# Three-stage tile ordering for the expert tail, with earlier loading and split storing of the second-to-last batch

A Trainium2 kernel in raw Bass, reviewed for correctness before it was run.

## The reference

~~~python
import numpy as np
import jax
import jax.numpy as jnp
def _softmax(x, axis=-1):
    return jax.nn.softmax(x, axis=axis)
def _gelu(x):
    return jax.nn.gelu(x, approximate=True)
def _silu(x):
    return jax.nn.silu(x)
def _sigmoid(x):
    return jax.nn.sigmoid(x)
def _layernorm(x, axis=-1, eps=1e-05):
    m = jnp.mean(x, axis=axis, keepdims=True)
    v = jnp.var(x, axis=axis, keepdims=True)
    return (x - m) / jnp.sqrt(v + eps)
def _scatter_add(tgt, idx, src, axis=0):
    return tgt.at[idx].add(src)
def _segment_sum(src, seg, n):
    return jax.ops.segment_sum(src, seg, n)
kernel_name = 'mk_seq_postln_d1_jaxref_r8_d602ba'
def setup_inputs(seed: int=0):
    np.random.seed(seed)
    _w = jnp.asarray
    def _L0_attn_setup():
        import jax, jax.numpy as jnp
        import numpy as np
        DIM = 128
        N_HEADS = 16
        B, T = (2, 256)
        key = jax.random.key(seed)
        ks = jax.random.split(key, 9)
        s = 1.0 / np.sqrt(DIM)
        return {'x': jax.random.normal(ks[0], (B, T, DIM), dtype=jnp.float32), 'Wq': jax.random.normal(ks[1], (DIM, DIM), dtype=jnp.float32) * s, 'bq': jnp.zeros((DIM,), dtype=jnp.float32), 'Wk': jax.random.normal(ks[2], (DIM, DIM), dtype=jnp.float32) * s, 'bk': jnp.zeros((DIM,), dtype=jnp.float32), 'Wv': jax.random.normal(ks[3], (DIM, DIM), dtype=jnp.float32) * s, 'bv': jnp.zeros((DIM,), dtype=jnp.float32), 'Wo': jax.random.normal(ks[4], (DIM, DIM), dtype=jnp.float32) * s, 'bo': jnp.zeros((DIM,), dtype=jnp.float32)}
    _L0_attn_in = _L0_attn_setup()
    def _L0_ffn_setup():
        import jax, jax.numpy as jnp
        import numpy as np
        B, S, D, E, F = (2, 128, 128, 14, 256)
        key = jax.random.key(seed)
        k0, k1, k2, k3 = jax.random.split(key, 4)
        h = jax.random.normal(k0, (B, S, D), jnp.float32)
        gate_w = jax.random.normal(k1, (E, D), jnp.float32) * 0.02
        w1 = jax.random.normal(k2, (E, D, F), jnp.float32) * (1.0 / np.sqrt(D).astype(np.float32))
        b1 = jnp.zeros((E, F), jnp.float32)
        w2 = jax.random.normal(k3, (E, F, D), jnp.float32) * (1.0 / np.sqrt(F).astype(np.float32))
        b2 = jnp.zeros((E, D), jnp.float32)
        return {'h': h, 'gate_w': gate_w, 'w1': w1, 'b1': b1, 'w2': w2, 'b2': b2}
    _L0_ffn_in = _L0_ffn_setup()
    _d = {'L0_attn_x': _L0_attn_in['x'], 'L0_attn_Wq': _L0_attn_in['Wq'], 'L0_attn_bq': _L0_attn_in['bq'], 'L0_attn_Wk': _L0_attn_in['Wk'], 'L0_attn_bk': _L0_attn_in['bk'], 'L0_attn_Wv': _L0_attn_in['Wv'], 'L0_attn_bv': _L0_attn_in['bv'], 'L0_attn_Wo': _L0_attn_in['Wo'], 'L0_attn_bo': _L0_attn_in['bo'], 'L0_ffn_gate_w': _L0_ffn_in['gate_w'], 'L0_ffn_w1': _L0_ffn_in['w1'], 'L0_ffn_b1': _L0_ffn_in['b1'], 'L0_ffn_w2': _L0_ffn_in['w2'], 'L0_ffn_b2': _L0_ffn_in['b2']}
    _x0 = _d['L0_attn_x']
    _d['L0_attn_x'] = jax.random.normal(jax.random.fold_in(jax.random.key(seed), 1), (8, 512, 128), dtype=_x0.dtype)
    del _x0
    return _d
def reference(L0_attn_x, L0_attn_Wq, L0_attn_bq, L0_attn_Wk, L0_attn_bk, L0_attn_Wv, L0_attn_bv, L0_attn_Wo, L0_attn_bo, L0_ffn_gate_w, L0_ffn_w1, L0_ffn_b1, L0_ffn_w2, L0_ffn_b2):
    def _L0_attn_ref(x, Wq, bq, Wk, bk, Wv, bv, Wo, bo):
        import jax, jax.numpy as jnp
        import numpy as np
        DIM = 128
        N_HEADS = 16
        B, T = (2, 256)
        Bv, Tv, d = x.shape
        n = N_HEADS
        hd = d // n
        Q = x @ Wq.T + bq
        K = x @ Wk.T + bk
        V = x @ Wv.T + bv
        Q = Q.reshape(Bv, Tv, n, hd).transpose(0, 2, 1, 3)
        K = K.reshape(Bv, Tv, n, hd).transpose(0, 2, 1, 3)
        V = V.reshape(Bv, Tv, n, hd).transpose(0, 2, 1, 3)
        scale = 1.0 / jnp.sqrt(jnp.asarray(d, dtype=x.dtype))
        scores = jnp.einsum('bnqd,bnkd->bnqk', Q, K) * scale
        causal = jnp.tril(jnp.ones((Tv, Tv), dtype=bool))
        scores = jnp.where(causal, scores, jnp.asarray(-jnp.inf, dtype=scores.dtype))
        attn = jax.nn.softmax(scores, axis=-1)
        out = jnp.einsum('bnqk,bnkd->bnqd', attn, V)
        out = out.transpose(0, 2, 1, 3).reshape(Bv, Tv, d)
        return out @ Wo.T + bo
    def _L0_ffn_ref(h, gate_w, w1, b1, w2, b2):
        import jax, jax.numpy as jnp
        import numpy as np
        B, S, D, E, F = (2, 128, 128, 14, 256)
        Bb, Ss, Dd = h.shape
        x = h.reshape(Bb * Ss, Dd)
        logits = x @ gate_w.T
        probs = jax.nn.softmax(logits, axis=-1)
        top2_p, top2_i = jax.lax.top_k(probs, 2)
        w = top2_p / jnp.maximum(top2_p.sum(-1, keepdims=True), 1e-10)
        hh = jnp.einsum('nd,edf->nef', x, w1) + b1
        hh = jax.nn.gelu(hh, approximate=False)
        all_out = jnp.einsum('nef,efd->ned', hh, w2) + b2
        n = jnp.arange(x.shape[0])
        out0 = all_out[n, top2_i[:, 0]]
        out1 = all_out[n, top2_i[:, 1]]
        moe_out = w[:, 0:1] * out0 + w[:, 1:2] * out1
        result = jnp.clip(x + moe_out, -100.0, 100.0).reshape(Bb, Ss, Dd)
        return result
    x = L0_attn_x
    x = _layernorm(x + _L0_attn_ref(x, L0_attn_Wq, L0_attn_bq, L0_attn_Wk, L0_attn_bk, L0_attn_Wv, L0_attn_bv, L0_attn_Wo, L0_attn_bo), axis=-1)
    x = _layernorm(x + _L0_ffn_ref(x, L0_ffn_gate_w, L0_ffn_w1, L0_ffn_b1, L0_ffn_w2, L0_ffn_b2), axis=-1)
    return x
_drawn_inputs = setup_inputs
def setup_inputs(seed=0):
    import zlib
    import numpy as np
    out = dict(_drawn_inputs(seed))
    spreads = {'L0_attn_bq': (0.0, 0.63),
     'L0_attn_bk': (0.0, 0.8),
     'L0_attn_bv': (0.0, 0.1),
     'L0_attn_bo': (0.0, 0.1),
     'L0_ffn_b1': (0.0, 0.348),
     'L0_ffn_b2': (0.0, 0.1)}
    factors = {}
    for name, (base, spread) in spreads.items():
        noise = np.random.default_rng([zlib.crc32(name.encode()), seed]).standard_normal(out[name].shape)
        drawn = base * np.exp(spread * noise) if base else spread * noise
        out[name] = jnp.asarray(drawn.astype(out[name].dtype))
    for name, factor in factors.items():
        out[name] = (out[name] * factor).astype(out[name].dtype)
    return out
~~~

## The kernel before

This version passed the check below.

Parts that the change does not touch are left out, as marked.

~~~python
from contextlib import ExitStack
import concourse.bass as bass
from concourse import mybir
ALU = mybir.AluOpType
ACT = mybir.ActivationFunctionType
AX = mybir.AxisListType
F32 = mybir.dt.float32
F32R = mybir.dt.float32r
BF16 = mybir.dt.bfloat16
I32 = mybir.dt.int32
def post_ln_attention_moe(nc, x, xT, WqT, bq, WkT, bk, WvT, bv, WoT, bo, gateT, w1, b1T, w2, b2, out):
    B, T, D = x.shape
    P = 128
    H = 16
    HD = D // H
    NQ = T // P
    NG = H // 4
    E, _, F = w1.shape
    FC = F // P
    NTOK = B * T
    TILES = NTOK // P
    TOPK = 2
    REG = NTOK + P
    ROW = D + 4
    DUMP = E * REG
    STEP = 16
    HLAG, YLAG = 2, 4
    RING = 4
    LOOK = 4
    WR = 8
    ADD_LAG = 4
    B1_AT, W2_AT, B2_AT, WCOLS = F, F + FC, 2 * F + FC, 2 * F + FC + D
    FIN = 4
    LEFT, LINKS = 2, 6
    NT = NTOK * TOPK // P + E - 1
    KNOWN = B - 2
    FULL = 32
    PARTS = 2 * E
    SETTLED = (KNOWN * T * TOPK + E * (P - 1)) // P
    assert FULL <= (KNOWN * T * TOPK - E * (P - 1)) // P
    SCALE = 1.0 / float(D) ** 0.5
    EPS = 1e-5
    NEG = -1e30
    NBANK = 10
    NUNIT = 5
    EB = NQ * E
    with ExitStack() as ctx:
        def sb(name, shape, dt=F32):
            return ctx.enter_context(nc.sbuf_tensor(name, shape, dt))
        def sem(name):
            return ctx.enter_context(nc.semaphore(name))
        dq = nc.dram_tensor("dq", [H, HD, 8, T], BF16).ap()
        dk = nc.dram_tensor("dk", [2, H, HD, 8, T], BF16).ap()
        xs_dram = nc.dram_tensor("xs_dram", [DUMP + P, ROW], F32).ap()
        o_dram = nc.dram_tensor("o_dram", [TOPK * NTOK, D], F32).ap()
# ... lines 56 to 62 left out
        DG = D + E
# ... lines 64 to 72 left out
        PER = NQ * TOPK * D
# ... lines 74 to 85 left out
        TB = T // 32
# ... lines 87 to 141 left out
        PICK = 8
        PICKS = ((0, 1, 2), (0, 2), (0, 4), (0,))
        PICK_OF = {("q", 1): (0, 0), ("q", 2): (1, 3), ("q", 3): (3, 4), ("k", 1): (0, 2), ("k", 2): (2, 1), ("k", 3): (3, 0)}
# ... lines 145 to 165 left out
        psum = ctx.enter_context(nc.psum_tensor("psum", [P, 8, T], F32))
# ... lines 167 to 170 left out
        S = {n: sem(n) for n in """
# ... lines 172 to 186 left out
        ITEMS = ("ot", "q", "k", "va", "vb", "on", "woa", "wob", "rk")
# ... lines 188 to 195 left out
        MISC = {
# ... lines 197 to 199 left out
        PART_STEP = 2
        UNIT_AT = {1: 0, 3: 1, 5: 2, 7: 3, 9: 4}
        STRIP = 32
        TWO = 2 * STRIP
        UNIT_PARTS = ([(7, 0)], [(6, 0), (0, 7 * TWO)], [(5, 0), (1, 6 * TWO)], [(4, 0), (2, 5 * TWO)], [(3, 0)])
        PV_AT = {4: (0,), 8: (1, 3, 2)}
        PV_LAST = {6: (0,), 9: (1, 3, 2)}
        PV_MASKS = {0: 4, 1: 4, 3: 5, 2: 6}
        PV_EXPS = {0: 7, 1: 9, 3: 9, 2: 10}
        OT_AT = (0, 8, -1)
        OT_LAST = (1, 0, -2)
        FOLD_AT = {0: 0, 3: 1, 6: 2}
        SHARED_AT = {(1, 4): "woa", (1, 6): "wob", (3, 9): "rk"}
        STATS_AT = {(1, 5): (0, 1), (1, 7): (2, 3)}
        AGGR_AT = (1, 8)
        LOGITS_AT = (2, 2)
        LN_AT = {(2, 6): (0, 1), (2, 8): (2, 3)}
        TOP_AT = {(2, 4): (0,), (2, 6): (1,), (2, 8): (2,), (3, 1): (3,), (3, 2): (4,), (3, 4): (5,), (3, 6): (6,)}
        RANK_AT = {(0, 1): (0,), (0, 3): (1,), (0, 5): (2,)}
        NTOP = 11
        LAST = {
# ... lines 221 to 228 left out
        TABLE_AT = ((2, 6), (3, 0), (3, 7), (3, 8))
        BIAS_AT = (0, 3)
        IDS_AT = (0, 4)
        OFFSET_AT = (2, 1)
        SCATTER_AT = {(0, 1): (0, 1), (1, 0): (2,), (1, 1): (3,), (2, 0): (4, 5), (2, 1): (6, 7)}
# ... lines 234 to 249 left out
        ORDER = sorted(MISC)
# ... lines 251 to 265 left out
        def lookup(engine, row, top, j):
            at = j if j < FULL else j - FULL
            _, found = nc.values_load_multi_w_load_instructions(
                tile_ei[j >= FULL][row:row + 1, at:at + LOOK], engines=(engine,), min_val=0, max_val=top,
                skip_runtime_bounds_check_because="the table's entries are clamped as they are made")
            return found
# ... lines 272 to 278 left out
        def lags(engine, j):
            return (1, 2) if j < TAIL_STEPS[engine] else (HLAG, YLAG)
        def late(engine, j, n):
            first = j - lags(engine, j)[n]
            return first if j < TAIL_STEPS[engine] or first >= TAIL_STEPS[engine] - (1, 2)[n] else -1
        TAIL = {
            "pe": {(0, 5): (0, 1), (0, 7): (2,), (0, 9): (3,), (1, 0): (4, 5), (1, 4): (6,),
                   (1, 6): (7, 8, 9, 10, 11)},
            "act": {(0, 5): (0, 1, 2, 3), (1, 0): (4, 5), (1, 4): (6, 7, 8), (2, 4): (9, 10), (3, 2): (11,)},
            "dve": {(0, 9): (4,), (1, 1): (5, 6), (1, 5): (7,), (1, 9): (8,), (2, 5): (9,), (2, 9): (10,),
                    (3, 3): (11,), (3, 7): (12,)}}
        DVE_AHEAD = 4
        SPREADS = ((0, 1), (2, 3), (4, 5))
        TAIL_STEPS = {"pe": 12, "act": 12, "dve": 13}
        TABLE_STEP = 13
        TAKE_STEP = 16
        OUT_AHEAD = 4
        OUT_FIRST = 9
        FIRST_STEPS = 17
        TAB_STEPS = 13
        DIAG_FROM = 14
        def tile_live(j, count=NT):
            return 0 <= j < count
        def seg(g, j):
            h = g % 2
            at = {0: h * T, 1: 2 * T + h * T, 3: 2 * T + h * T + 3 * P, 2: 4 * T + h * 2 * P}[j]
            return at, T - P * j
        def pad_rows(eng, engine, first, end):
            eng.wait_ge(S["free_known"], 1)
# ... lines 308 to 314 left out
        def _(sp):
# ... lines 316 to 384 left out
            def load_tiles(first, end):
                for j in range(first, end):
                    if (j - first) % LOOK == 0:
                        found = lookup(mybir.EngineType.SP, 1, DUMP, j)
                    if j >= STEP:
                        sp.wait_ge(y_scattered[j % STEP], 16 * (j // STEP))
                    sp.dma_start(xs[:, j % STEP, :], xs_dram[bass.ds(found[(j - first) % LOOK], P), :]
                                 ).then_inc(xs_loaded[j % STEP], 16)
            def body(b, odd):
                for c in range(NG):
# ... lines 395 to 427 left out
                    if c == 0 and b == B:
                        sp.wait_ge(S["tables_ready"], 1)
                        for parity in range(2):
                            sp.wait_ge(scattered[parity], KNOWN // 2 * NQ * TOPK * 16)
                        load_tiles(0, STEP)
                    if c == 2 and live(b - 1):
# ... lines 434 to 439 left out
            batches(body)
            load_tiles(STEP, STEP + OUT_FIRST)
            pad_rows(sp, mybir.EngineType.SP, 0, E // 2)
            pad_rows(sp, mybir.EngineType.SP, E // 2, E)
            sp.dma_start(xs_dram[DUMP:DUMP + P, :], pad[:]).then_inc(S["padded"], 16)
            load_tiles(STEP + OUT_FIRST, FULL)
            sp.wait_ge(S["padded"], 16 * (E + 1))
            for parity in range(2):
                sp.wait_ge(scattered[parity], B // 2 * NQ * TOPK * 16)
            sp.wait_ge(S["tables_ready"], 2)
            load_tiles(FULL, NT)
            def load_results(q):
                sp.dma_start(fin_o(q).rearrange("p i k d -> p (i k) d"),
                             o_dram[q * T * TOPK:(q + 1) * T * TOPK, :].rearrange("(p r) d -> p r d", p=P)
                             ).then_inc(o_loaded[q], 16)
            def store_results(q, rows):
                sp.dma_start(out[q].rearrange("(i p) d -> p i d", p=P)[:, rows[0]:rows[-1] + 1, :],
                             xr[:, q * T:(q + 1) * T].rearrange("p (i d) -> p i d", i=NQ)[:, rows[0]:rows[-1] + 1, :]
                             ).then_inc(out_stored, 16)
            for n in range(STEP):
                sp.wait_ge(y_scattered[n], 16 * -(-(SETTLED - n) // STEP))
            sp.wait_ge(S["pv_filled"], NG * B)
            for q in range(KNOWN):
                if q >= 2:
                    sp.wait_ge(o_loaded[q - 2], 16)
                load_results(q)
            for n in range(STEP):
                sp.wait_ge(y_scattered[n], 16 * -(-(NT - n) // STEP))
            for q in range(KNOWN, B):
                load_results(q)
            for q in range(B - LEFT):
                sp.wait_ge(S["fin_ready"], NQ * (q + 1))
                store_results(q, range(NQ))
            for half in range(2):
                sp.wait_ge(S["fin_last"], LINKS + 2 * half + 2)
                store_results(B - 1, (2 * half, 2 * half + 1))
                sp.wait_ge(S["fin_ready"], NQ * (B - 2) + 2 * half + 2)
                store_results(B - 2, (2 * half, 2 * half + 1))
            sp.wait_ge(out_stored, 16 * (B + 2))
        @block.gpsimd
        def _(pool):
            pool.memset(ident[:], 0.0).then_inc(S["idents_ready"], 1)
            pool.memset(nident[:], 0.0).then_inc(S["masks_ready"], 1)
            pool.memset(picks, 0.0).then_inc(S["picks_ready"], 1)
            pool.memset(k_ones[:], 0.0).then_inc(S["picks_ready"], 1)
            pool.wait_ge(S["masks_ready"], 1)
            pool.affine_select(out=nident[:], in_=nident[:], compare_op=ALU.not_equal, fill=-1.0, base=0,
                               pattern=[[-1, P]], channel_multiplier=1).then_inc(S["masks_ready"], 1)
            done_picks = 2
            for n, rows in enumerate(PICKS):
# ... lines 490 to 527 left out
            def reciprocal_spread(b):
                pool.wait_ge(S["aggr_ready"], NQ * (b + 1))
                pool.tensor_scalar(vpe[:], mv[:, :, 1], EPS, None, ALU.add).then_inc(S["vpe_ready"], 1)
                pool.tensor_scalar(moff[:], mv[:, :, 0], -1.0, None, ALU.mult).then_inc(S["moff_link"], 1)
                pool.wait_ge(S["vpe_ready"], b + 1)
                pool.tensor_tensor(rstd[:], vpe[:], mhalf[:], ALU.pow).then_inc(S["rstd_ready"], 1)
# ... lines 534 to 536 left out
            def body(b, odd):
                for c in range(NG):
                    if live(b):
                        n = (b * NG + c) * NBANK
                        for p in range(2):
# ... lines 542 to 544 left out
                            for upto, view in () if last_group(b, c) else (
                                    (4, pr[:, 0:4 * T].rearrange("p (n t) -> p n t", t=T)[:, :, 0:P]),
                                    (4, pr[:, 2 * T:4 * T].rearrange("p (n t) -> p n t", t=T)[:, :, 3 * P:4 * P]),
                                    (5, pr[:, 4 * T:5 * T].rearrange("p (n t) -> p n t", t=2 * P)[:, :, 0:P])):
                                pool.wait_ge(S["exp_done"], n + 5 * p + upto)
                                pool.affine_select(out=view, in_=view, compare_op=ALU.is_ge, fill=0.0, base=0,
                                                   pattern=[[0, view.shape[1]], [1, P]], channel_multiplier=-1
# ... lines 552 to 570 left out
            def add_bias(b):
                pool.wait_ge(S["x_loaded"], 16 * (b + 1))
                if not (b == 0):
                    pool.wait_ge(drained["wob"], b)
                else:
                    pool.wait_ge(S["bo_folded"], 1)
                pool.wait_ge(drained["vb"], b + 1)
                pool.tensor_tensor(xbo[:], xb[:], bo_bc[:].unsqueeze(1).to_broadcast([P, NQ, DG]),
                                   ALU.add).then_inc(S["xbo_ready"], 1)
            def place_ids(b, odd):
# ... lines 581 to 587 left out
                pool.wait_ge(S["x1_ids"], TOPK * (b + 1))
                pool.tensor_scalar(slot[:], slot[:], float(T * TOPK), None, ALU.add).then_inc(S["slot_ready"], 1)
            def send_rows(b, c, p, odd):
                at = LAST["scatter"] if closing(b) else SCATTER_AT
# ... lines 592 to 603 left out
            def put_out(first, end):
                for j in range(first, end):
                    u = j % STEP
                    pool.wait_ge(S["y_copied"], j + 1)
                    pool.indirect_dma_start(
                        o_dram, bass.IndirectOffsetOnAxis(xs[:, u, D:D + 1].bitcast(I32), 0), y_sb[:, u, :], None,
                        bounds_check=TOPK * NTOK - 1, oob_is_err=False).then_inc(y_scattered[u], 16)
            batches(body)
            put_out(OUT_FIRST, NT)
            def spread(n):
# ... lines 614 to 616 left out
                rs, off, mv_of = (t[:, at:at + count] for t in (fin_rs, fin_off, fin_mv))
                pool.tensor_scalar(rs, mv_of[:, :, :, 1], EPS, None, ALU.add).then_inc(S["fin_terms"], 1)
                pool.tensor_scalar(off, mv_of[:, :, :, 0], -1.0, None, ALU.mult).then_inc(S["fin_terms"], 1)
                pool.wait_ge(S["fin_terms"], 3 * n + 2)
                pool.tensor_tensor(rs, rs, mhalf[:].unsqueeze(1).to_broadcast([P, count, NQ]), ALU.pow
# ... lines 622 to 627 left out
        def _(act):
# ... lines 629 to 649 left out
            def keep_values(b, item):
# ... lines 651 to 659 left out
                act.activation(xb[:, first:first + 2, D:DG], halves[:, :, D:DG], ACT.Copy
                               ).then_inc(drained[item], 1)
            def layernorm_rows(b, rows, odd):
                if not (b < 2):
# ... lines 664 to 730 left out
            def diagonal(n):
                q, k, i = n // (TOPK * NQ), n // NQ % TOPK, n % NQ
                act.activation(diag[:, q, k, i, :], ident[:], ACT.Copy,
                               scale=gw[:, 4 + k, q * NQ + i:q * NQ + i + 1]).then_inc(S["diag_ready"], 1)
            for j in range(TAIL_STEPS["act"], NT + HLAG):
                step(j)
                if j == DIAG_FROM:
# ... lines 738 to 740 left out
            act.activation(fin_root[:, LEFT, 0:1], k_ones[:], ACT.Sqrt)
            def scale_rows(q, rows):
                for n in rows:
                    at = xr[:, q * T + P * n:q * T + P * n + P]
                    act.activation(at, at, ACT.Identity, bias=fin_off[:, q, n:n + 1], scale=fin_rs[:, q, n:n + 1]
                                   ).then_inc(S["fin_ready"], 1)
            for q in range(B - LEFT):
                act.wait_ge(S["fin_off"], 1 + [q in these for these in SPREADS].index(True))
                scale_rows(q, range(NQ))
                if q == B - LEFT - 1:
                    act.wait_ge(S["fin_last"], 1)
                    act.activation(fin_root[:, 0:LEFT], fin_var[:], ACT.Sqrt).then_inc(S["fin_rooted"], 1)
            act.wait_ge(S["fin_last"], LINKS)
            scale_rows(B - 2, range(NQ))
        @block.tensor
        def _(pe):
            def columns(out, stationary, moving, **flags):
                for g in range(4):
                    last = pe.matmul(out[32 * g:32 * g + 32], stationary[:, 32 * g:32 * g + 32], moving,
                                     skip_group_check=True, **flags)
                return last
            def whole_or_columns(b, out, stationary, moving, start):
                if b == 0:
                    return pe.matmul(out, stationary, moving, start=start, stop=True, skip_group_check=True)
                return columns(out, stationary, moving, start=start, stop=True)
            def score_unit(b, c, u):
# ... lines 767 to 799 left out
            def score_bank(b, c, k):
# ... lines 801 to 816 left out
                last.then_inc(S["st_filled"], 1)
            def pv(b, c, tiles):
                n = b * NG + c
                if last_group(b, c):
                    pe.wait_ge(S["exp_done"], NBANK * n + max(PV_EXPS[j] for j in tiles))
                else:
                    pe.wait_ge(S["masked"], 6 * n + max(PV_MASKS[j] for j in tiles))
                if 0 in tiles:
                    pe.wait_ge(drained["vb"], b + 1)
                    if c % 2 == 0 and n >= 2:
                        pe.wait_ge(drained["ot"], n // 2)
                for j in tiles:
                    for g in range(4):
# ... lines 830 to 850 left out
            def shared(b, c, k, item, odd):
# ... lines 852 to 857 left out
                elif prev is not None:
                    pe.wait_ge(drained[prev[0]], prev[1])
                if item in ("q", "k"):
                    if item == "k" and b == 0:
# ... lines 862 to 872 left out
                if item in ("woa", "wob"):
                    if closing(ob) and item == "woa":
                        pe.wait_ge(S["tables_ready"], 1)
                    pe.wait_ge(drained["on"], ob + 1)
                    for n in range(2):
                        i = n if item == "woa" else n + 2
# ... lines 879 to 924 left out
            def turn_table(n):
                if n == 0:
                    pe.wait_ge(drained["rk"], B - 1)
                    pe.wait_ge(S["first_link"], FIRST_STEPS)
                else:
                    pe.wait_ge(drained["rk"], B)
                    pe.wait_ge(S["tab_link"], TAB_STEPS)
                pe.transpose(ps_m[0:2, 0:P], tile_tab[:], ident[:]).then_inc(S["tab_T"], 1)
# ... lines 933 to 936 left out
            def fold(part):
                if part == 0:
                    pe.wait_ge(drained["vb"], 1)
                    pe.wait_ge(S["wo_loaded"], 16 * 9)
                    pe.transpose(ps_m[:, 0:P], wo_sb[:, 0:D], ident[:])
# ... lines 942 to 954 left out
            def step(j):
                first, second = late("pe", j, 0), late("pe", j, 1)
                if tile_live(j):
                    r = j % STEP
                    pe.wait_ge(xs_loaded[r], 16 * (j // STEP + 1))
                    if j >= 2:
                        pe.wait_ge(S["xsT_copied"], j - 1)
# ... lines 962 to 965 left out
                if tile_live(first):
                    pe.wait_ge(S["xsT_copied"], first + 1)
                    pe.wait_ge(S["w_copied"], first + 1)
                    if first >= 2:
                        pe.wait_ge(S["gelu_done"], first - 1)
# ... lines 971 to 974 left out
                if tile_live(second):
# ... lines 976 to 980 left out
                    elif second == FULL + 2:
                        pe.wait_ge(drained["ot"], NG * B // 2)
                    elif second == FULL + 3:
                        pe.wait_ge(S["tables_ready"], 2)
# ... lines 985 to 1019 left out
            batches(body)
            for j in range(TAIL_STEPS["pe"], NT + YLAG):
                if j == TABLE_STEP:
                    turn_table(1)
                step(j)
            def residual(q):
                for n in range(NQ):
                    pe.matmul(psum[:, q, P * n:P * n + P], ident[:], xr[:, q * T + P * n:q * T + P * n + P],
                              start=(n == 0), stop=False, skip_group_check=True)
            def weighted(q):
                pe.wait_ge(S["diag_ready"], (q + 1) * TOPK * NQ)
                pe.wait_ge(o_loaded[q], 16)
                for n in range(NQ):
                    for k in range(TOPK):
                        last = pe.matmul(psum[:, q, P * n:P * n + P], diag[:, q, k, n, :], fin_o(q)[:, n, k, :],
                                         start=False, stop=(k == TOPK - 1), skip_group_check=True)
                last.then_inc(S["summed"], 1)
            pe.wait_ge(S["xr_copied"], 16 * B)
            pe.wait_ge(S["xsT_copied"], NT)
            pe.wait_ge(S["gelu_done"], NT)
            for q in range(KNOWN):
                if q == 4:
                    pe.wait_ge(S["y_copied"], NT)
                residual(q)
                weighted(q)
            for q in range(KNOWN, B):
                residual(q)
            for q in range(KNOWN, B):
                weighted(q)
        @block.vector
        def _(dve):
            def linker(s, base):
                n = [0]
                def link(ins):
                    n[0] += 1
                    ins.then_inc(s, 1)
                    dve.wait_ge(s, base + n[0])
                return link
            marks, turned = ov[:, 0, :], onT_sb[:, 0:32]
            dve.memset(marks, 0.0).then_inc(S["scratch_src"], 1)
# ... lines 1060 to 1064 left out
            dve.wait_ge(S["scratch_src"], 3)
            dve.tensor_copy(filler[:, 1, :], turned[:, 0:1].to_broadcast([P, 2 * T])).then_inc(S["scratch_src"], 1)
            dve.memset(mean_w[:], 1.0 / D).then_inc(S["const_ready"], 1)
            for h in range(2):
                dve.memset(kst[64 * h:64 * h + 64, :, 1 - h, :, :], 0.0).then_inc(S["st_zeroed"], 1)
            dve.memset(ones[:], 1.0).then_inc(S["const_ready"], 1)
            dve.memset(vst[:, :, :, 0:16], 0.0)
            dve.memset(vst[:, :, :, 16 + HD + 1:48], 0.0).then_inc(S["const_ready"], 1)
            dve.memset(vst[:, :, :, 16 + HD:16 + HD + 1], 1.0).then_inc(S["const_ready"], 1)
            for buffers in x1s:
                for buffer in buffers:
                    dve.memset(buffer[:, :, D:ROW], 0.0)
            dve.memset(jumps[:, 0, 0:E - 1], 1.0)
            dve.memset(jumps[:, 0, E - 1:E], 1.0 - E)
            dve.memset(jumps[:, 0, E:PARTS], 1.0)
            dve.memset(begins[:, PARTS:PARTS + 1], 0.0)
            dve.wait_ge(S["bias_means"], 1)
            dve.tensor_tensor(wv_sb[:, D:DG], gate_sb[:], psum[:, 3, 0:E], ALU.subtract).then_inc(S["gate_centred"], 1)
            dve.wait_ge(S["picks_ready"], 2 + sum(len(rows) for rows in PICKS) + 4)
            dve.wait_ge(S["picked"], 1)
            dve.tensor_scalar(kst[64:P, 0, 1, 0, :], psum[64:P, 5, :], k_ones[64:P, 0:1], None, ALU.add
                              ).then_inc(S["stacked_dve"], 1)
            dve.wait_ge(S["picked"], 3)
            dve.tensor_copy(qst[:, 0, 0, :], psum[:, 2, :]).then_inc(S["stacked_dve"], 1)
            dve.wait_ge(S["picked"], 2)
            dve.tensor_scalar(kst[64:P, 0, 1, 1, :], psum[64:P, 6, :], k_ones[64:P, 0:1], None, ALU.add
                              ).then_inc(S["stacked_dve"], 1)
            def fold(part):
# ... lines 1093 to 1114 left out
            def normalise(b, c):
                pairs = (b * NG + c) // 2
                dve.wait_ge(S["pv_filled"], b * NG + c + 1)
                if not (pairs < 1):
                    dve.wait_ge(S["o_ready"], pairs)
                dve.transpose(ov[:].rearrange("p n w -> p (n w)"), ps_o).then_inc(drained["ot"], 1)
                dve.wait_ge(drained["ot"], pairs + 1)
                halves = ov[:].rearrange("p n (two w) -> p n two w", two=2)
                dve.reciprocal(rz[:].unsqueeze(3), halves[:, :, :, HD:HD + 1]).then_inc(S["rz_ready"], 1)
# ... lines 1124 to 1128 left out
                if c == NG - 1:
                    if not (b == 0):
                        dve.wait_ge(filled["wob"], b)
                    dve.wait_ge(S["o_ready"], pairs + 1)
                    dve.transpose(onT_sb[:], o_sb[:].rearrange("p n w -> p (n w)")).then_inc(drained["on"], 1)
            def split_maxima(b, c):
                n = b * NG + c
                dve.wait_ge(S["s_reduced"], NUNIT * (n + 1))
                halves = nmax[:, c, :].bitcast(BF16)
                low, high = (halves.rearrange("p (s two) -> p two s", two=2)[:, part_of, :] for part_of in range(2))
                dve.tensor_tensor(low, nmax[:, c, :], high, ALU.subtract).then_inc(S["m_split"], 1)
                dve.wait_ge(S["m_split"], n + 1)
                if not (n < 2):
# ... lines 1142 to 1150 left out
            def last_variance():
                dve.wait_ge(S["aggr_ready"], NQ * B)
                dve.tensor_scalar(vpe[:], mv[:, :, 1], EPS, None, ALU.add).then_inc(S["vpe_ready"], 1)
            def last_offset():
                dve.wait_ge(S["rstd_ready"], B)
                dve.scalar_tensor_tensor(out=moff[:], in0=mv[:, :, 0], scalar=-1.0, in1=rstd[:], op0=ALU.mult,
                                         op1=ALU.mult).then_inc(S["moff_ready"], 1)
            def last_bias():
                dve.wait_ge(S["x_loaded"], 16 * B)
                dve.wait_ge(drained["wob"], B - 1)
                dve.wait_ge(drained["vb"], B)
                dve.tensor_tensor(xbo[:], xb[:], bo_bc[:].unsqueeze(1).to_broadcast([P, NQ, DG]),
                                  ALU.add).then_inc(S["xbo_ready"], 1)
            def statistics(b, rows):
                dve.wait_ge(drained["woa" if rows[0] == 0 else "wob"], b + 1)
                for i in rows:
                    dve.bn_stats(st[:, i, :], y[:, i, 0:D]).then_inc(S["stats_ready"], 1)
# ... lines 1168 to 1171 left out
            def shared(b, c, item, odd):
# ... lines 1173 to 1176 left out
                if item in ("woa", "wob"):
# ... lines 1178 to 1182 left out
                    dve.tensor_tensor(y[:, first:first + 2, :], halves, xbo[:, first:first + 2, :], ALU.add
                                      ).then_inc(done, 1)
                if item == "rk":
                    dve.wait_ge(filled["rk"], ob + 1)
                    dve.wait_ge(S["top_link"], NTOP * (ob + 1))
                    dve.tensor_tensor(rank[:], ps_m[:, 0:EB].rearrange("p (i e) -> p i e", i=NQ),
                                      nxt[:].unsqueeze(1).to_broadcast([P, NQ, E]), ALU.add
                                      ).then_inc(S["rank_link"], 1)
                    dve.wait_ge(S["rank_link"], 3 * ob + 1)
                    dve.tensor_tensor(nxt[:], nxt[:], ps_m[:, EB:EB + E], ALU.add).then_inc(done, 1)
            def logits(b):
                dve.wait_ge(drained["wob"], b + 1)
                dve.wait_ge(S["rstd_ready"], b + 1)
                dve.tensor_tensor(lg_of(b), y[:, :, D:DG], bc(rstd[:]), ALU.mult).then_inc(S["lg_link"], 1)
# ... lines 1197 to 1204 left out
            def top_part(b, part):
# ... lines 1206 to 1228 left out
                    top_wait(b, 10)
                    dve.tensor_tensor(hot[:, 1], rev[:], bc(top_i[:, 1, :]), ALU.is_equal).then_inc(link, 1)
                    top_wait(b, 11)
                    dve.tensor_tensor(hotb[:], hot[:, 0], hot[:, 1], ALU.add).then_inc(S["hot_ready"], 1)
                if part == 6 and b == B - 1:
                    top_wait(b, 11)
                    every = lgm[:].rearrange("p (t e) -> p t e", e=E)
                    dve.tensor_tensor(every, every, top_v[:, 0, :].unsqueeze(2).to_broadcast([P, TILES, E]),
                                      ALU.subtract).then_inc(link, 1)
                    dve.tensor_tensor(dm[:], top_v[:, 1, :], top_v[:, 0, :], ALU.subtract).then_inc(link, 1)
            def counts():
                return dve.tensor_tensor(tabs[:, 0, :], nxt[:], reg0[:], ALU.subtract)
            def tiles(table, last_part):
                rows_of, tiles_of = tabs[:, 0, :], tabs[:, 1, :]
                table(dve.tensor_scalar(rows_of, rows_of, 1.0 / P, last_part - 0.5 + 1.0 / 512, ALU.mult, ALU.add))
                table(dve.tensor_copy(tabs_i[:], rows_of))
                table(dve.tensor_copy(tiles_of, tabs_i[:]))
            def entries(table):
                passed, moved, upto, step_to = (tabs[:, n, :] for n in range(4))
                table(dve.tensor_scalar(passed, upto, tile_no[:, 0:1], None, ALU.is_le))
                table(dve.tensor_tensor(moved, passed, step_to, ALU.mult))
                table(dve.tensor_reduce(tile_tab[:], tabs[:, 0:2, :], AX.X, ALU.add))
            def clamps(table):
                table(dve.tensor_scalar(tile_tab[:, 0:1], tile_tab[:, 0:1], float(E - 1), float(WCOLS), ALU.min,
                                        ALU.mult))
                table(dve.tensor_scalar(tile_tab[:, 1:2], tile_tab[:, 1:2], float(DUMP), None, ALU.min))
            def first_table(part):
                tiles_of, upto, step_to = (tabs[:, n, :] for n in range(1, 4))
                if part == 0:
                    dve.wait_ge(S["iota_ready"], 8)
                    dve.wait_ge(drained["rk"], KNOWN)
                    dve.memset(unit[:], 1.0).then_inc(S["first_link"], 1)
                    counts().then_inc(S["first_link"], 1)
                elif part == 1:
                    dve.wait_ge(S["first_link"], 2)
                    table = linker(S["first_link"], 2)
                    tiles(table, 0.0)
                    table(dve.tensor_scalar(begins[:, E:PARTS], tabs[:, 0, :], (P - 1.0) / P, None, ALU.add))
                    table(dve.tensor_tensor_scan(upto, unit[:, 0:E], tiles_of, 0.0, ALU.mult, ALU.add))
                    table(dve.tensor_scalar(step_to, tiles_of, -float(P), float(REG), ALU.mult, ALU.add))
                    table(dve.tensor_tensor(region[:, 0:E], upto, tiles_of, ALU.subtract))
                    table(dve.tensor_scalar(region[:, 0:E], region[:, 0:E], -1.0, float(FULL), ALU.mult, ALU.add))
                    table(dve.scalar_tensor_tensor(out=done, in0=region[:, 0:E], scalar=0.0, in1=tiles_of,
                                                   op0=ALU.max, op1=ALU.min))
                    entries(table)
                    table(dve.scalar_tensor_tensor(out=tile_tab[:, 1:2], in0=tile_no[:], scalar=float(P),
                                                   in1=tile_tab[:, 1:2], op0=ALU.mult, op1=ALU.add))
                    clamps(table)
                else:
                    table = linker(S["first_link"], FIRST_STEPS)
                    settled = begins[:, E:PARTS]
                    table(dve.tensor_copy(tabs_i[:], settled))
                    table(dve.tensor_copy(settled, tabs_i[:]))
                    table(dve.tensor_tensor(to_do[:, 0:E], settled, done, ALU.subtract))
                    table(dve.tensor_tensor(region[:], begins[:, 1:PARTS + 1], begins[:, 0:PARTS], ALU.subtract))
                    table(dve.tensor_scalar(region[:], region[:], float(P), None, ALU.mult))
                    table(dve.scalar_tensor_tensor(out=region[:], in0=jumps[:, 0, :], scalar=float(REG), in1=region[:],
                                                   op0=ALU.mult, op1=ALU.add))
                    table(dve.tensor_tensor(rest[:], tile_no[:], done[:, 0:1], ALU.add))
            def second_table():
                dve.wait_ge(drained["rk"], B)
                dve.tensor_copy(first_free[:], nxt[0:1, :]).then_inc(S["free_known"], 1)
                table = linker(S["tab_link"], 0)
                table(counts())
                tiles(table, (P - 1.0) / P)
                table(dve.tensor_tensor(to_do[:, E:PARTS], tabs[:, 1, :], begins[:, E:PARTS], ALU.subtract))
                table(dve.tensor_tensor_scan(upto2[:], unit[:], to_do[:], 0.0, ALU.mult, ALU.add))
                table(dve.scalar_tensor_tensor(out=jumps[:, 1, :], in0=to_do[:], scalar=-float(P), in1=region[:],
                                               op0=ALU.mult, op1=ALU.add))
                table(dve.tensor_scalar(passed2[:], upto2[:], tile_no[:, 0:1], None, ALU.is_le))
                table(dve.tensor_tensor(jumped[:], jumps[:], passed2[:].unsqueeze(1).to_broadcast([P, 2, PARTS]),
                                        ALU.mult))
                table(dve.tensor_reduce(tile_tab[:], jumped[:], AX.X, ALU.add))
                table(dve.scalar_tensor_tensor(out=tile_tab[:, 1:2], in0=rest[:], scalar=float(P),
                                               in1=tile_tab[:, 1:2], op0=ALU.mult, op1=ALU.add))
                clamps(table)
            def take_table(n):
                dve.wait_ge(S["tab_T"], n + 1)
# ... lines 1307 to 1309 left out
            def step(j):
# ... lines 1311 to 1320 left out
                if tile_live(j):
# ... lines 1322 to 1327 left out
                    dve.tensor_copy(expert(j),
                                    experts[:].rearrange("p e f -> p (e f)")[:, bass.ds(found[j // LOOK][j % LOOK], WCOLS)]
                                    ).then_inc(S["w_copied"], 1)
            def gates():
                dve.wait_ge(S["gate_exp"], 2)
# ... lines 1333 to 1342 left out
            def rank_part(b, part, odd):
                link = S["rank_link"]
                if part == 0:
                    dve.wait_ge(drained["rk"], b + 1)
                    dve.tensor_tensor(placed[:], hot[:], rank[:].unsqueeze(1).to_broadcast([P, TOPK, NQ, E]), ALU.mult
                                      ).then_inc(link, 1)
# ... lines 1349 to 1423 left out
            for q in range(B + 1):
# ... lines 1425 to 1429 left out
                if g >= 0:
# ... lines 1431 to 1433 left out
                    for n in range(NQ):
                        dve.bn_stats(fin_st[:, g % 2, n, :], xr[:, g * T + P * n:g * T + P * n + P]).then_inc(S["fin_moments"], 1)
                    for n in range(NQ):
                        dve.wait_ge(S["fin_moments"], 2 * NQ * g + n + 1)
# ... lines 1438 to 1457 left out
_NAMES = ['x', 'xT', 'WqT', 'bq', 'WkT', 'bk', 'WvT', 'bv', 'WoT', 'bo', 'gateT', 'w1', 'b1T', 'w2', 'b2']
def kernel(**inputs):
# ... lines 1460 to 1476 left out
    for name in _NAMES:
        v = _np.ascontiguousarray(laid[name])
        arrays[f"in_{name}"] = v
        args.append(nc.dram_tensor(f"in_{name}", v.shape, _mybir.dt.from_np(v.dtype), kind="ExternalInput").ap())
    out = nc.dram_tensor("out", laid['x'].shape, F32, kind="ExternalOutput").ap()
# ... lines 1482 to 1485 left out
~~~

## The change

The tail orders expert tiles so that results for the first B-2 batches land before the last tiles are run. This version adds a third section to the tile table, the tiles needed once B-1 batches are counted. Batch B-2 can then be loaded and summed while the final tiles are still in flight. To shorten the end further, the Pool statistics for batches 4 and 5 are split, the PE takes every batch in one plain loop, and the Scalar queue stores batch B-2 while SP stores batch B-1.

~~~diff
--- before.py
+++ after.py
@@ -34,10 +34,10 @@
     LEFT, LINKS = 2, 6
     NT = NTOK * TOPK // P + E - 1
     KNOWN = B - 2
     FULL = 32
-    PARTS = 2 * E
-    SETTLED = (KNOWN * T * TOPK + E * (P - 1)) // P
+    PARTS = 3 * E
+    SETTLED = {upto: (upto * T * TOPK + E * (P - 1)) // P for upto in (KNOWN, B - 1)}
     assert FULL <= (KNOWN * T * TOPK - E * (P - 1)) // P
     SCALE = 1.0 / float(D) ** 0.5
     EPS = 1e-5
     NEG = -1e30
@@ -287,9 +287,9 @@
             "act": {(0, 5): (0, 1, 2, 3), (1, 0): (4, 5), (1, 4): (6, 7, 8), (2, 4): (9, 10), (3, 2): (11,)},
             "dve": {(0, 9): (4,), (1, 1): (5, 6), (1, 5): (7,), (1, 9): (8,), (2, 5): (9,), (2, 9): (10,),
                     (3, 3): (11,), (3, 7): (12,)}}
         DVE_AHEAD = 4
-        SPREADS = ((0, 1), (2, 3), (4, 5))
+        SPREADS = ((0, 1), (2, 3), (4,), (5,))
         TAIL_STEPS = {"pe": 12, "act": 12, "dve": 13}
         TABLE_STEP = 13
         TAKE_STEP = 16
         OUT_AHEAD = 4
@@ -455,27 +455,28 @@
             def store_results(q, rows):
                 sp.dma_start(out[q].rearrange("(i p) d -> p i d", p=P)[:, rows[0]:rows[-1] + 1, :],
                              xr[:, q * T:(q + 1) * T].rearrange("p (i d) -> p i d", i=NQ)[:, rows[0]:rows[-1] + 1, :]
                              ).then_inc(out_stored, 16)
-            for n in range(STEP):
-                sp.wait_ge(y_scattered[n], 16 * -(-(SETTLED - n) // STEP))
+            def landed(tiles):
+                for n in range(STEP):
+                    sp.wait_ge(y_scattered[n], 16 * -(-(tiles - n) // STEP))
+            landed(SETTLED[KNOWN])
             sp.wait_ge(S["pv_filled"], NG * B)
             for q in range(KNOWN):
                 if q >= 2:
                     sp.wait_ge(o_loaded[q - 2], 16)
                 load_results(q)
-            for n in range(STEP):
-                sp.wait_ge(y_scattered[n], 16 * -(-(NT - n) // STEP))
-            for q in range(KNOWN, B):
-                load_results(q)
+            landed(SETTLED[B - 1])
+            sp.wait_ge(S["w_copied"], NT)
+            load_results(B - 2)
+            landed(NT)
+            load_results(B - 1)
             for q in range(B - LEFT):
                 sp.wait_ge(S["fin_ready"], NQ * (q + 1))
                 store_results(q, range(NQ))
             for half in range(2):
                 sp.wait_ge(S["fin_last"], LINKS + 2 * half + 2)
                 store_results(B - 1, (2 * half, 2 * half + 1))
-                sp.wait_ge(S["fin_ready"], NQ * (B - 2) + 2 * half + 2)
-                store_results(B - 2, (2 * half, 2 * half + 1))
             sp.wait_ge(out_stored, 16 * (B + 2))
         @block.gpsimd
         def _(pool):
             pool.memset(ident[:], 0.0).then_inc(S["idents_ready"], 1)
@@ -750,9 +751,16 @@
                 if q == B - LEFT - 1:
                     act.wait_ge(S["fin_last"], 1)
                     act.activation(fin_root[:, 0:LEFT], fin_var[:], ACT.Sqrt).then_inc(S["fin_rooted"], 1)
             act.wait_ge(S["fin_last"], LINKS)
-            scale_rows(B - 2, range(NQ))
+            q = B - 2
+            for half in range(2):
+                scale_rows(q, (2 * half, 2 * half + 1))
+            for half in range(2):
+                act.wait_ge(S["fin_ready"], NQ * q + 2 * half + 2)
+                act.dma_start(out[q].rearrange("(i p) d -> p i d", p=P)[:, 2 * half:2 * half + 2, :],
+                              xr[:, q * T:(q + 1) * T].rearrange("p (i d) -> p i d", i=NQ)[:, 2 * half:2 * half + 2, :]
+                              ).then_inc(out_stored, 16)
         @block.tensor
         def _(pe):
             def columns(out, stationary, moving, **flags):
                 for g in range(4):
@@ -1036,16 +1044,12 @@
                 last.then_inc(S["summed"], 1)
             pe.wait_ge(S["xr_copied"], 16 * B)
             pe.wait_ge(S["xsT_copied"], NT)
             pe.wait_ge(S["gelu_done"], NT)
-            for q in range(KNOWN):
+            for q in range(B):
                 if q == 4:
                     pe.wait_ge(S["y_copied"], NT)
                 residual(q)
-                weighted(q)
-            for q in range(KNOWN, B):
-                residual(q)
-            for q in range(KNOWN, B):
                 weighted(q)
         @block.vector
         def _(dve):
             def linker(s, base):
@@ -1073,11 +1077,11 @@
             dve.memset(vst[:, :, :, 16 + HD:16 + HD + 1], 1.0).then_inc(S["const_ready"], 1)
             for buffers in x1s:
                 for buffer in buffers:
                     dve.memset(buffer[:, :, D:ROW], 0.0)
-            dve.memset(jumps[:, 0, 0:E - 1], 1.0)
-            dve.memset(jumps[:, 0, E - 1:E], 1.0 - E)
-            dve.memset(jumps[:, 0, E:PARTS], 1.0)
+            for at in range(0, PARTS, E):
+                dve.memset(jumps[:, 0, at:at + E - 1], 1.0)
+                dve.memset(jumps[:, 0, at + E - 1:at + E], 1.0 - E if at + E < PARTS else 1.0)
             dve.memset(begins[:, PARTS:PARTS + 1], 0.0)
             dve.wait_ge(S["bias_means"], 1)
             dve.tensor_tensor(wv_sb[:, D:DG], gate_sb[:], psum[:, 3, 0:E], ALU.subtract).then_inc(S["gate_centred"], 1)
             dve.wait_ge(S["picks_ready"], 2 + sum(len(rows) for rows in PICKS) + 4)
@@ -1237,10 +1241,10 @@
                                       ALU.subtract).then_inc(link, 1)
                     dve.tensor_tensor(dm[:], top_v[:, 1, :], top_v[:, 0, :], ALU.subtract).then_inc(link, 1)
             def counts():
                 return dve.tensor_tensor(tabs[:, 0, :], nxt[:], reg0[:], ALU.subtract)
-            def tiles(table, last_part):
-                rows_of, tiles_of = tabs[:, 0, :], tabs[:, 1, :]
+            def tiles(table, last_part, tiles_of):
+                rows_of = tabs[:, 0, :]
                 table(dve.tensor_scalar(rows_of, rows_of, 1.0 / P, last_part - 0.5 + 1.0 / 512, ALU.mult, ALU.add))
                 table(dve.tensor_copy(tabs_i[:], rows_of))
                 table(dve.tensor_copy(tiles_of, tabs_i[:]))
             def entries(table):
@@ -1261,10 +1265,10 @@
                     counts().then_inc(S["first_link"], 1)
                 elif part == 1:
                     dve.wait_ge(S["first_link"], 2)
                     table = linker(S["first_link"], 2)
-                    tiles(table, 0.0)
-                    table(dve.tensor_scalar(begins[:, E:PARTS], tabs[:, 0, :], (P - 1.0) / P, None, ALU.add))
+                    tiles(table, 0.0, tiles_of)
+                    table(dve.tensor_scalar(begins[:, E:2 * E], tabs[:, 0, :], (P - 1.0) / P, None, ALU.add))
                     table(dve.tensor_tensor_scan(upto, unit[:, 0:E], tiles_of, 0.0, ALU.mult, ALU.add))
                     table(dve.tensor_scalar(step_to, tiles_of, -float(P), float(REG), ALU.mult, ALU.add))
                     table(dve.tensor_tensor(region[:, 0:E], upto, tiles_of, ALU.subtract))
                     table(dve.tensor_scalar(region[:, 0:E], region[:, 0:E], -1.0, float(FULL), ALU.mult, ALU.add))
@@ -1275,12 +1279,15 @@
                                                    in1=tile_tab[:, 1:2], op0=ALU.mult, op1=ALU.add))
                     clamps(table)
                 else:
                     table = linker(S["first_link"], FIRST_STEPS)
-                    settled = begins[:, E:PARTS]
+                    settled = begins[:, E:2 * E]
                     table(dve.tensor_copy(tabs_i[:], settled))
                     table(dve.tensor_copy(settled, tabs_i[:]))
-                    table(dve.tensor_tensor(to_do[:, 0:E], settled, done, ALU.subtract))
+                    dve.wait_ge(drained["rk"], B - 1)
+                    table(counts())
+                    tiles(table, (P - 1.0) / P, begins[:, 2 * E:PARTS])
+                    table(dve.tensor_tensor(to_do[:, 0:2 * E], begins[:, E:PARTS], begins[:, 0:2 * E], ALU.subtract))
                     table(dve.tensor_tensor(region[:], begins[:, 1:PARTS + 1], begins[:, 0:PARTS], ALU.subtract))
                     table(dve.tensor_scalar(region[:], region[:], float(P), None, ALU.mult))
                     table(dve.scalar_tensor_tensor(out=region[:], in0=jumps[:, 0, :], scalar=float(REG), in1=region[:],
                                                    op0=ALU.mult, op1=ALU.add))
@@ -1289,10 +1296,10 @@
                 dve.wait_ge(drained["rk"], B)
                 dve.tensor_copy(first_free[:], nxt[0:1, :]).then_inc(S["free_known"], 1)
                 table = linker(S["tab_link"], 0)
                 table(counts())
-                tiles(table, (P - 1.0) / P)
-                table(dve.tensor_tensor(to_do[:, E:PARTS], tabs[:, 1, :], begins[:, E:PARTS], ALU.subtract))
+                tiles(table, (P - 1.0) / P, tabs[:, 1, :])
+                table(dve.tensor_tensor(to_do[:, 2 * E:PARTS], tabs[:, 1, :], begins[:, 2 * E:PARTS], ALU.subtract))
                 table(dve.tensor_tensor_scan(upto2[:], unit[:], to_do[:], 0.0, ALU.mult, ALU.add))
                 table(dve.scalar_tensor_tensor(out=jumps[:, 1, :], in0=to_do[:], scalar=-float(P), in1=region[:],
                                                op0=ALU.mult, op1=ALU.add))
                 table(dve.tensor_scalar(passed2[:], upto2[:], tile_no[:, 0:1], None, ALU.is_le))
~~~

## The check

The check is the build for the chip, then a run in the instruction-level simulator with its race detector on. The run must end, and the outputs must be finite and agree with the reference within bounds. The ways it can end:

A. it passes
B. a data race: two accesses to the same memory (SBUF, PSUM or DRAM) that nothing orders, a PSUM bank conflict among them
C. a semaphore race: a wait that different increments can meet, or an increment or clear that is not ordered with a wait and can change what the wait sees
D. deadlock or hang: instructions wait on each other for ever, whether the build finds the cycle, the simulator stops, or the run times out
E. NaN or inf turns up in an output or on the way
F. wrong values: finite, but they differ from the reference by more than the check allows
G. a read of memory that was never written or still holds another tile's data, or an access out of bounds
H. the build refuses the kernel: no space, an operand or instruction that the hardware rules do not allow, or a check of the builder such as low-precision accumulation
I. the chip stops the program with an error

## The review, before the run

**Position of `first_table(2)` (least trusted).** It now holds `dve.wait_ge(drained["rk"], B - 1)` and `counts()`.
- DVE itself makes that increment, in the `rk` drain. Run before the drain of batch 6, the wait hangs DVE. Run after the drain of batch 7, `nxt` counts eight batches and the middle section is wrong.
- The call site is left out. Part 0 must read `nxt` after six batches, so (2,6) and (3,0) belong to iteration B-1. In the earlier version `turn_table(0)` already waits for `drained["rk"]` of B-1, so the first transpose falls after that iteration's `rk`.
- `second_table` needs `rk` of B, so it comes after the last `rk` drain. The last two entries of `TABLE_AT`, (3,7) and (3,8), read most naturally as the first transpose and part 2 in iteration B-1, between its `rk` drain and the last one. There `nxt` holds exactly seven batches.

**Table arithmetic.** E=14, PARTS=42.
- `begins` holds done tiles, ceil after six batches, ceil after seven batches, then the closing 0.
- `to_do[:, 0:2 * E]` takes adjacent differences, and `second_table` fills `2 * E:PARTS`.
- `jumps` is 1-E at 13 and 27 and 1.0 at 41, so the expert index wraps twice.
- Moving from section p to p+1 changes the row by P·(begins[p+1]-begins[p]-to_do[p]) plus the REG jump, which is right.
- Past the end, the row is at least DUMP and is clamped.
- The rounding constant gives ceil: 128k rows give k+0.494, and 128k+1 rows give k+0.502.

**Link counts.**
- Parts 0 and 1 still make 2+15=17 increments, which is `FIRST_STEPS`.
- Part 2 grows from 7 to 11. No visible wait names that total.
- `second_table` still makes 13, which is `TAB_STEPS`.
- Reuse of `tabs_i` and `tabs[:, 0, :]` is ordered by the linker's wait after every step.

**Early load of batch 6.**
- `SETTLED` is 61 and 69, from (7168+1778)//128=69. Rows are placed per expert in batch order, so every batch-6 row is in a tile below 69.
- `landed(69)` asks 80 of slots 0 to 4 and 64 of the others. A slot's next scatter follows its previous one through the wait in `load_tiles`, so the counts are unambiguous.
- Later scatters write only batch-7 rows. Loading batches 0 to 5 beside tiles 61 to 76 already worked this way.

**SBUF under `fin_o(6)`.**
- The old guard was all scatters landed.
- The new one adds `sp.wait_ge(S["w_copied"], NT)`, which fits storage laid over `experts`, whose visible tail reader is the DVE copy. The definition is left out, so this alias is a smaller doubt.
- SP has issued every tile load by then, so the wait cannot starve DVE.

**PE order and PSUM.** Each batch keeps its own bank `psum[:, q, :]`. Banks 4 to 7 still follow the `y_copied` NT wait at `q == 4`. Residual precedes weighted per bank, and the order of `summed` is unchanged. Moving residual 7 behind weighted 6 costs only time.

**Spreads.** `fin_off` is awaited at 1 plus the index, so 3 for batch 4 and 4 for batch 5. Pool's `3 * n + 2` is per spread, and the slices use `at` and `count`. The loop over spreads is left out; it must follow `len(SPREADS)`.

**Stores.** ACT makes four more `fin_ready` increments, then waits for 26 and 28 before its own DMAs, so the activations have completed. `out_stored` receives 6 from SP for early batches, 2 for batch 7 and 2 from ACT. That is 10·16=160, equal to `16 * (B + 2)`. The final wait needs every increment, so two queues sharing the semaphore is sound.

**Shapes.** The tensors indexed by PARTS must be allocated by that name. Growth is about half a KiB per partition. Numerics do not change.

A 78%, B 5%, C 2%, D 7%, E 1%, F 3%, G 1%, H 3%, I 0%

Forecast: A.

## The result

The version passed the check. It also gave the right result on a Trainium2 chip.

## An earlier try

An earlier version of this change produced NaN or inf:

~~~text
NonfiniteError: xs_dram has 1848 nan elements, 10.9375%
~~~

From that version to this one:

~~~diff
--- before.py
+++ after.py
@@ -1074,19 +1074,19 @@
             dve.memset(ones[:], 1.0).then_inc(S["const_ready"], 1)
             dve.memset(vst[:, :, :, 0:16], 0.0)
             dve.memset(vst[:, :, :, 16 + HD + 1:48], 0.0).then_inc(S["const_ready"], 1)
             dve.memset(vst[:, :, :, 16 + HD:16 + HD + 1], 1.0).then_inc(S["const_ready"], 1)
             for buffers in x1s:
                 for buffer in buffers:
                     dve.memset(buffer[:, :, D:ROW], 0.0)
             for at in range(0, PARTS, E):
                 dve.memset(jumps[:, 0, at:at + E - 1], 1.0)
-                dve.memset(jumps[:, 0, at + E - 1:at + E], 1.0 - E)
+                dve.memset(jumps[:, 0, at + E - 1:at + E], 1.0 - E if at + E < PARTS else 1.0)
             dve.memset(begins[:, PARTS:PARTS + 1], 0.0)
             dve.wait_ge(S["bias_means"], 1)
             dve.tensor_tensor(wv_sb[:, D:DG], gate_sb[:], psum[:, 3, 0:E], ALU.subtract).then_inc(S["gate_centred"], 1)
             dve.wait_ge(S["picks_ready"], 2 + sum(len(rows) for rows in PICKS) + 4)
             dve.wait_ge(S["picked"], 1)
             dve.tensor_scalar(kst[64:P, 0, 1, 0, :], psum[64:P, 5, :], k_ones[64:P, 0:1], None, ALU.add
                               ).then_inc(S["stacked_dve"], 1)
             dve.wait_ge(S["picked"], 3)
             dve.tensor_copy(qst[:, 0, 0, :], psum[:, 2, :]).then_inc(S["stacked_dve"], 1)
~~~

## Which parts matter

Each of these was run through the same check:

- the change without its part at lines 476 to 754 (from `sp.wait_ge(S["fin_ready"], NQ * (B - 2) + 2 * half + 2)`) of the kernel before: passed the check

## Why

**The past-end entry of the table.** `jumps[:, 0, :]` holds the expert step taken when a table entry has been passed. With E=14 and PARTS=42, `1.0 - E if at + E < PARTS else 1.0` puts -13 at entries 13 and 27, and 1 at entry 41. The first two wrap the expert index to 0 for the next section.

A tile beyond the last real one has passed all 42 entries.
- Its steps add up to 0 + 0 + 14, and `clamps` brings expert 14 down to E-1.
- Its row is 14·REG plus P·(j - total), where `total` is the number of real tiles. The REG part alone is DUMP, and the clamp makes it exactly DUMP.
- SP wrote that block with `sp.dma_start(xs_dram[DUMP:DUMP + P, :], pad[:])`, and waits for `S["padded"]` at 16·(E+1) before it issues `load_tiles(FULL, NT)`.

**The earlier try decides this place.** There entry 41 was also 1-E, and that is the only printed difference.
- The steps of a past-end tile then add up to 0, and its row becomes P·(j - total). It walks from the start of expert 0's region again.
- Nothing clamps it, since the row is far below DUMP.
- Once it passes expert 0's last real tile it can read rows that were never written.
- The message fits. A tile load is 128·132 = 16896 elements. 1848 of them is 14 rows of 132, and 14/128 is 10.9375%. That would be a tile partly in the pad rows and partly beyond them. The body of `pad_rows` is left out, so that last detail is inferred.

**Section arithmetic.** `to_do[:, 0:2 * E]` subtracts entries of `begins` that lie E apart, the same expert in two sections that follow each other, and `region` subtracts neighbouring entries, so the middle and last sections continue where the section before stopped. The rounding term gives a ceiling: 128k rows give k+0.494, and 128k+1 rows give k+0.502.

**Early load of batch B-2.** Seven batches need at most (7168+1778)//128 = 69 tiles. `landed(SETTLED[B - 1])` asks 80 of slots 0 to 4 and 64 of the rest, so tiles 0 to 68 have landed. Asking only for the 61 of six batches could, by the printed waits, leave later batch-6 rows unordered with the load; not run.

**Order of `counts()` in part 2.** It must run after the seventh `rk` drain and before the eighth. The new `dve.wait_ge(drained["rk"], B - 1)` waits for an increment that DVE itself makes, so the drain must precede it in DVE code order. The call site is left out. The pass rules out a hang there; it does not by itself show that the eighth drain comes later.

**Buffer under the loaded rows.** `sp.wait_ge(S["w_copied"], NT)` stands before `load_results(B - 2)`. SP has issued every tile load earlier in its code, so DVE can finish its copies and the wait cannot close a cycle. What `fin_o(6)` overlays is left out. Whether dropping this wait races was not run.

**Stores.** `out_stored` gets 16 from each of 10 DMAs whichever queue issues them: 6 for the early batches, 2 for B-1 and 2 for B-2. That is 160, equal to `16 * (B + 2)`. The version without the part at lines 476 to 754 passed too, so moving B-2's stores to ACT is not needed for correctness. ACT waits for `fin_ready` at 26 and 28 before its DMAs.

**Not settled.** One input draw is shown. The split of `SPREADS`, the `w_copied` wait and the plain PE loop were not removed one by one, and no timing is shown.

## On a chip

This version also gave the right result on a Trainium2 chip, so the simulator and the chip agree for the inputs run. The two queues that share `out_stored` do not complete in a fixed order, as the Trainium skill's "DMA: Bandwidth & Descriptors" says, but the only wait shown on it asks for all ten DMAs. Whether the earlier table slip would have been noticed on a chip, where unwritten rows need not be NaN, was not run.

## The review in hindsight

The forecast was right. The deciding step was "`jumps` is 1-E at 13 and 27 and 1.0 at 41, so the expert index wraps twice", together with "Past the end, the row is at least DUMP and is clamped". Those two lines cover exactly the entry that the earlier try had wrong, and the first can be read off the conditional in the memset.

The review gave this two short bullets and its least trust to the position of `first_table(2)`, whose call site is left out. It never said what a third -13 would do, although that case separates a working table from reads of unwritten rows.

One statement went further than the printed code: "`begins` holds done tiles" was given as fact, while the definition of `done` is left out. The replaced line `settled, done` beside the new `begins[:, 0:2 * E]` supports it but does not prove it.

The count of `out_stored` held, and the run without the store part shows that the rest of the change passes without it.

## What to carry to other kernels

When a table built from cumulative steps gains a section, work out the sum for an index beyond the last entry as well as for the real ones. The last section often needs a different closing step from the inner ones, because a clamp only catches values that run off on its own side. When a nonfinite count is reported, divide it by the row length: here 1848 over 132 gave 14 whole rows, which fits unwritten rows, though a fault in row-wise arithmetic could fill whole rows too.
